# A change to a kernel

A Trainium2 kernel in raw Bass. Each change is traced through the code before it is run; then its result is given, and at the end why.

## The inputs

The reference program's inputs, by name, type and shape:

~~~text
x: float32 [128, 64, 128]
ctx_1024: float32 [128, 64, 128]
mask_1x1xSxS2_if1: int32 [1, 1, 64, 64]
mask_BxS2_if1: int32 [128, 64]
g_xattn: float32 [4]
g_ffn: float32 [4]
L0_xattn_Wq: float32 [128, 128]
L0_xattn_Wk: float32 [128, 128]
L0_xattn_Wv: float32 [128, 128]
L0_xattn_Wp: float32 [128, 128]
L0_xattn_bp: float32 [128]
L0_ffn_ln_gamma: float32 [128]
L0_ffn_ln_beta: float32 [128]
L0_ffn_router_w: float32 [8, 128]
L0_ffn_gate_up_w: float32 [8, 768, 128]
L0_ffn_down_w: float32 [8, 128, 384]
L0_ffn_shared_gate_up_w: float32 [256, 128]
L0_ffn_shared_down_w: float32 [128, 128]
L1_xattn_Wq: float32 [128, 128]
L1_xattn_bq: float32 [128]
L1_xattn_Wk: float32 [128, 128]
L1_xattn_bk: float32 [128]
L1_xattn_Wv: float32 [128, 128]
L1_xattn_bv: float32 [128]
L1_xattn_Wo: float32 [128, 128]
L1_xattn_bo: float32 [128]
L1_ffn_gate_w: float32 [8, 128]
L1_ffn_gate_b: float32 [8]
L1_ffn_rms_w: float32 [8]
L1_ffn_w1: float32 [8, 128, 256]
L1_ffn_b1: float32 [8, 256]
L1_ffn_w2: float32 [8, 256, 128]
L1_ffn_b2: float32 [8, 128]
L2_xattn_w_q: float32 [128, 128]
L2_xattn_w_k: float32 [128, 128]
L2_xattn_w_v: float32 [128, 128]
L2_xattn_w_o: float32 [128, 128]
L2_ffn_weight: float32 [128, 128]
L2_ffn_bias: float32 [128]
L3_xattn_Wq: float32 [16, 128, 8]
L3_xattn_bq: float32 [16, 8]
L3_xattn_Wk: float32 [16, 128, 8]
L3_xattn_bk: float32 [16, 8]
L3_xattn_Wv: float32 [16, 128, 8]
L3_xattn_bv: float32 [16, 8]
L3_xattn_Wo: float32 [128, 128]
L3_xattn_bo: float32 [128]
L3_ffn_router_w: float32 [8, 128]
L3_ffn_w1: float32 [8, 512, 128]
L3_ffn_b1: float32 [8, 512]
L3_ffn_w2: float32 [8, 128, 512]
L3_ffn_b2: float32 [8, 128]
~~~

## The kernel

This version passes the check below. Parts that the changes do not touch are left out, as marked.

~~~python
from contextlib import ExitStack
import numpy as np
import concourse.bass as bass
from concourse import mybir
F32 = mybir.dt.float32
F16 = mybir.dt.float16
BF16 = mybir.dt.bfloat16
F8 = mybir.dt.float8e4
I32 = mybir.dt.int32
ALU = mybir.AluOpType
ACT = mybir.ActivationFunctionType
AX = mybir.AxisListType.X
P = 128
BATCH, SEQ, D = 128, 64, 128
H, DH = 16, 8
TOK = BATCH * SEQ
TILES = TOK // P
LT = 4
CW = LT * P
CHUNKS = TILES // LT
# ... lines 21 to 25 left out
E = 8
EPS = 1e-5
NEG = 1e30
# ... lines 29 to 36 stand in the diff
ATT = [0, 1, 3, 5]
FFP = {1: 2, 2: 4}
GT = 8
NG = TILES // GT
REGION = TOK + 256
# ... lines 42 to 54 stand in the diff
            return ctx.enter_context(nc.sbuf_tensor(name, shape, dt))
        def psum(name, width):
            return ctx.enter_context(nc.psum_tensor(name, [P, width], F32))
        sems = {}
        def sem(name):
            sems[name] = ctx.enter_context(nc.semaphore(name))
            return sems[name]
        x_sb = sb("x_sb", [P, (TILES + LT) * D])
        work = sb("work", [P, 4096])
# ... lines 64 to 74 left out
        wg = w_ffn[:, 0:WBUF * 1156].rearrange("p (b n) -> p b n", b=WBUF)
        mh = work[:, 0:2048].rearrange("p (b n) -> p b n", b=2)
        msg = work[:, 2048:3584].rearrange("p (b n) -> p b n", b=2)
        ctxT = sb("ctxT", [P, 2, CW])
# ... lines 79 to 81 left out
        qT = sb("qT", [P, 2, CW])
        kT = sb("kT", [P, CW])
        kv_rot = sb("kv_rot", [P, CW])
# ... lines 85 to 91 stand in the diff
        mx = sb("mx", [P, H])
        ident = sb("ident", [P, P])
# ... lines 94 to 98 left out
        rows = sb("rows", [1, 4, D])
# ... lines 100 to 112 left out
        b2 = sb("b2", [E, D])
        rw = sb("rw", [P, 3, E])
# ... lines 115 to 122 stand in the diff
        mmv = sb("mmv", [P, GT, 2])
        mrstd = sb("mrstd", [P, 2, GT])
        mlg = sb("mlg", [P, 5, GT * E])
        msel = sb("msel", [P, NG, 2, GT, E], BF16)
        mrk = sb("mrk", [P, 2, GT, E])
        mcol = sb("mcol", [P, 10, GT])
        mask16 = sb("mask16", [P, GT, E], BF16)
# ... lines 130 to 136 stand in the diff
        tcon = sb("tcon", [P, 32 + NB + E * E])
        tn = sb("tn", [P, 4, E])
        tj = sb("tj", [1, 5, NB])
        table = sb("table", [1, NB, 2], I32)
        padrow = sb("padrow", [1, E], I32)
# ... lines 142 to 149 left out
        psX = psum("psX", 512)
# ... lines 151 to 156 left out
        watt_in, wffn_in, mask_in, out_done, x_rest = map(sem, ("watt_in", "wffn_in", "mask_in", "out_done", "x_rest"))
        init, setup, wq_ok, phase_done = map(sem, ("init", "setup", "wq_ok", "phase_done"))
# ... lines 159 to 161 left out
        s_ps, s_max, s_sub, p_ok, t_ps, pt_ok, pv_ps, rd_ok, at_sb = map(
            sem, ("s_ps", "s_max", "s_sub", "p_ok", "t_ps", "pt_ok", "pv_ps", "rd_ok", "at_sb"))
        s_go, ln_d = map(sem, ("s_go", "ln_d"))
        bv_ok, gb_ps, gb_ok, x_b, y_ps, x_up = map(sem, ("bv_ok", "gb_ps", "gb_ok", "x_b", "y_ps", "x_up"))
        m_ok = sem("m_ok")
        FF = {}
        for n in (1,):
            FF[n] = {k: sem(f"{k}{n}") for k in ("up_ps", "act_ok", "dn_ps", "g_done", "r_ps", "r_seq", "r_act", "r_exp")}
        MO = {}
# ... lines 171 to 184 stand in the diff
        CREDITED = [pt_ok, s_sub, t_ps, pv_ps, at_sb, y_ps, x_up, s_ps,
# ... lines 186 to 188 left out
        def val(i, u, per, plus):
            return per * u + plus if i is None else i * (2 * per) + (per * u + plus)
# ... lines 191 to 193 left out
        def xs(i, u, t, n=1):
            if i is None:
                return x_sb[:, (u * LT + t) * D:(u * LT + t + n) * D]
            return x_sb[:, bass.ds(i * (2 * CW) + (u * LT + t) * D, n * D)]
# ... lines 198 to 209 left out
        def v3(ap, n):
            return ap.rearrange("p (a b) -> p a b", a=n)
        block = ctx.enter_context(nc.Block())
        @block.sync
        def _(sp):
            nconst = [0]
            def load(dst, src, s=const_in, **kw):
                sp.dma_start(dst, src, **kw).then_inc(s, 16)
                nconst[0] += s is const_in
# ... lines 219 to 227 left out
            load(rbc[:, :, :], a["rbc"].broadcast_to([P, 4, E]))
            load(bias2[:, :], a["L2_bias"].broadcast_to([P, D]))
# ... lines 230 to 235 stand in the diff
            assert nconst[0] == N_CONST
            sp.wait_ge(init, N_INIT)
            def attention(lay):
# ... lines 239 to 241 left out
                def ctx_load(i, u):
                    if i is None:
                        src = a["ctxT"][:, u * CW:(u + 1) * CW]
                        if u >= 2:
                            v_ready(sp, lay, i, u - 2)
                    else:
                        src = a["ctxT"][:, bass.ds(sp.snap(i * (2 * CW) + u * CW), CW)]
                        v_ready(sp, lay, i, u - 2)
                    sp.dma_start(ctxT[:, u % 2, :], src).then_inc(ctx_in[u % 2], 16)
                def spread_k(i, u):
                    b = u % 2
                    if lay == 0:
                        sp.wait_ge(kt_ok, val(i, u, 1, 1))
                    else:
                        sp.wait_ge(q_ev, val(i, u, QUSES[lay], qbase(lay) + 1))
                    for h in range(H):
                        sp.dma_start(kexp[DH * h:DH * h + DH, b, h % PAIRS, :], kT[DH * h:DH * h + DH, :]).then_inc(kexp_in, 16)
                def masks(i, u):
                    at = slice(u * LT, u * LT + LT) if i is None else bass.ds(sp.snap(i * (2 * LT) + u * LT), LT)
                    sp.wait_ge(m_ok, val(i, u, 1, 1))
# ... lines 262 to 267 stand in the diff
                    load(x_tiles[:, LT:, :], x_dram[:, LT:, :], x_rest)
                spread_k(None, 0)
# ... lines 270 to 272 left out
                ctx_load(None, 2)
# ... lines 274 to 285 stand in the diff
                sp.wait_ge(ctx_in[0], 160 * (lay + 1))
                sp.wait_ge(ctx_in[1], 144 * (lay + 1))
            def experts(lay):
                m = MO[lay]
                sp.wait_ge(m["tab"], 1)
                for x in range(E):
                    row = sp.value_load(padrow[0:1, x:x + 1], min_val=0, max_val=E * REGION - SLOT)
                    sp.dma_start(xg[bass.ds(row, SLOT), :].rearrange("(t p) d -> p t d", p=P),
                                 zeros[:, :, :]).then_inc(pad_done, 16)
                sp.wait_ge(pad_done, 16 * E * (1 + lay // 3))
                sp.wait_ge(m["sc_done"], 16 * 2 * TILES)
                def rows_in(j):
# ... lines 298 to 303 stand in the diff
                    b = j % WBUF
                    if j >= WBUF:
                        sp.wait_ge(m["dn_ps"], j - WBUF + 1)
                        if lay == 3:
                            sp.wait_ge(m["y_ok"], j - WBUF + 1)
                    row = sp.value_load(table[0:1, j, 1:2], min_val=0, max_val=(E - 1) * P)
                    sp.dma_start(wg[:, b, 0:WROW[lay]], a[f"wmoe{lay}"][bass.ds(row, P), :]).then_inc(m[f"wl{b}"], 16)
# ... lines 311 to 313 left out
                for j in range(NB):
                    if j + WBUF < NB:
# ... lines 316 to 328 stand in the diff
            experts(0)
# ... lines 330 to 337 left out
            barrier(sp, 7)
# ... lines 339 to 345 stand in the diff
            for s in CREDITED:
                e.sem_inc(s, K0)
            n_init = [0]
            def fill(ap, v):
                e.memset(ap, v).then_inc(init, 1)
                n_init[0] += 1
# ... lines 352 to 357 left out
            fill(macc[:, :, :, :], 0.0)
# ... lines 359 to 371 stand in the diff
            def ln(ph, i, u):
                n = val(i, u, 1, ph * NP + 1)
                e.wait_ge(ln_mv, n)
                e.tensor_tensor(ve[:, :], mv[:, :, 1], eps[:, :], ALU.add).then_inc(ln_eps, 1)
# ... lines 376 to 403 left out
            def x_bias(lay, i, u):
                if lay == 2:
                    return
# ... lines 407 to 452 stand in the diff
                    turn(i, 2)
# ... lines 454 to 500 left out
            def results_out(lay):
# ... lines 502 to 511 stand in the diff
            barrier(e, 1)
# ... lines 513 to 525 left out
            barrier(e, 8)
# ... lines 527 to 533 stand in the diff
            e.wait_ge(init, N_INIT)
            e.wait_ge(const_in, 16 * N_CONST)
            e.dma_start(xg[E * REGION:, :].rearrange("(t p) d -> p t d", p=P),
                        zeros[:, :, :]).then_inc(zero_done, 16)
            e.activation(tg[:, :], tg[:, :], ACT.Tanh).then_inc(setup, 1)
            def xt(ph, i, u):
                n = val(i, u, 1, ph * NP + 1)
                e.wait_ge(xt_ps, n)
                if i is not None or u >= 2:
# ... lines 543 to 545 left out
                    else:
                        e.wait_ge(FF[1]["up_ps"], val(i, u - 1, sum(GROUPS[1]), K0))
# ... lines 548 to 619 left out
                def turn(i, u):
                    for s in range(LT):
                        if s == 1:
                            q_out(lay, i, u + 1)
                        if s == 3 and (i is not None or u + 2 <= CHUNKS):
                            xt(ATT[lay], i, u + 2)
                        p_high(lay, i, *ahead(u, s, 1))
                        exps(lay, i, *ahead(u, s, 2))
                        if s == 0:
                            v_out(lay, i, u + 1)
                        if s == 2:
                            k_out(lay, i, u + 2)
                    inverse(lay, i, u)
# ... lines 633 to 748 left out
            dispatch(3)
# ... lines 750 to 755 stand in the diff
            e.wait_ge(init, N_INIT)
            e.wait_ge(const_in, 16 * N_CONST)
# ... lines 758 to 868 left out
                def turn(i, u):
                    for s in range(LT):
                        scores(lay, i, *ahead(u, s, 2))
                        if s == 1:
                            q_proj(lay, i, u + 1)
                        if s == 3 and (i is not None or u + 2 <= CHUNKS):
                            ln_t(ATT[lay], i, u + 2)
                        p_turn(lay, i, *ahead(u, s, 1))
                        weigh(lay, i, u, s)
                        if s == 0:
                            v_proj(lay, i, u + 1)
                        if s == 2:
                            k_proj(lay, i, u + 2)
                        if s == 3 and (i is not None or u > 0):
                            out_proj(lay, i, u - 1)
# ... lines 884 to 900 left out
            def dispatch(lay):
                m = MO[lay]
                def turn_x(g, c):
                    n = 2 * g + c
                    if c == 0:
                        e.wait_ge(m["xn"], g + 1)
# ... lines 907 to 913 stand in the diff
                    if c == 0 and g >= 1:
                        e.wait_ge(m["seq"], MSTEPS[lay] * (g - 1) + 2)
                    for t in range(LT):
                        mm = e.matmul(psQ[:, (c * LT + t) * E:(c * LT + t + 1) * E], xT[:, c, t * P:(t + 1) * P],
                                      rw[:, 0 if lay == 0 else 2, :], start=True, stop=True)
                    if c == 1:
                        mm.then_inc(m["r_ps"], 1)
# ... lines 921 to 957 left out
                e.wait_ge(m["seq"], MSTEPS[lay] * NG)
                e.matmul(psO[:, 0:E], ones16[:, :], macc[:, lay // 3, NG % 2, :], start=True, stop=True).then_inc(m["cnt_ps"], 1)
            def experts(lay):
                m, n = MO[lay], HB[lay]
                def turn_x(j):
                    b = j % WBUF
                    e.wait_ge(m[f"xl{b}"], 16 * (j // WBUF + 1))
# ... lines 965 to 971 stand in the diff
                    x = xgT[:, b, :]
                    e.wait_ge(m["wl%d" % (j % WBUF)], 16 * (j // WBUF + 1))
                    e.wait_ge(m["t_sb"], j + 1)
                    if lay == 0:
                        if j >= 2:
                            e.wait_ge(m["h_ok"], j - 1)
# ... lines 978 to 980 left out
                        for k in range(2):
                            mm = e.matmul(psB[b][1][:, k * SLOT:(k + 1) * SLOT], w[:, (3 + k) * P:(4 + k) * P], x,
                                          start=True, stop=True)
                        mm.then_inc(m["up_ps"], 1)
                    else:
                        if j >= 2:
                            e.wait_ge(m["act_ok"], j - 1)
                        for k in range(4):
                            mm = e.matmul(psB[b][0][:, k * SLOT:(k + 1) * SLOT], w[:, k * P:(k + 1) * P], x,
                                          start=True, stop=True)
                            if k % 2 == 1:
                                mm.then_inc(m["up_ps"], 1)
                def down(j):
# ... lines 994 to 1000 stand in the diff
                            mm = e.matmul(psY[:, t * D:(t + 1) * D], mh[:, b, k * SLOT + t * P:k * SLOT + (t + 1) * P],
                                          w[:, d0 + k * D:d0 + (k + 1) * D], start=(k == 0), stop=(k == n - 1),
                                          skip_group_check=True)
                    mm.then_inc(m["dn_ps"], 1)
# ... lines 1005 to 1088 left out
        def _(dve):
# ... lines 1090 to 1143 left out
            def normalise(lay, i, u):
                e.wait_ge(rd_ok, val(i, u, 1, lay * CHUNKS + 1))
                e.wait_ge(y_ps, val(i, u, 1, K0 + lay * CHUNKS))
                e.tensor_tensor(aT[:, :], psO[:, :], rden[:, :], ALU.mult).then_inc(at_sb, 1)
            def x_update(lay, i, u):
# ... lines 1149 to 1151 left out
                e.scalar_tensor_tensor(xs(i, u, 0, LT), psX[:, :], tg[:, lay:lay + 1], xs(i, u, 0, LT),
                                       ALU.mult, ALU.add).then_inc(x_up, 1)
# ... lines 1154 to 1178 stand in the diff
                ln(ATT[lay], None, 1)
                for s in range(2):
                    shift(lay, None, 0, s)
                def turn(i, u):
                    more = i is not None or u + 2 <= CHUNKS
                    for s in range(LT):
                        shift(lay, i, *ahead(u, s, 2))
                        if s == 0:
                            if i is not None or u >= 2:
                                x_update(lay, i, u - 2)
                            if lay == 2:
# ... lines 1190 to 1211 stand in the diff
                return rt[:, k, :].rearrange("p (t x) -> p t x", t=LT)
# ... lines 1213 to 1218 left out
            def dispatch(lay):
                m = MO[lay]
                def per8(k):
                    return mlg[:, k, :].rearrange("p (t x) -> p t x", t=GT)
                def col(k):
                    return mcol[:, k, :].rearrange("p (a b) -> p a b", b=1).broadcast_to([P, GT, E])
                def row(k):
                    return rbc[:, k:k + 1, :].broadcast_to([P, GT, E])
                def stats(g):
# ... lines 1228 to 1230 left out
                    for t in range(GT):
                        mm = e.bn_aggr(mmv[:, t, :], mst[:, t, :])
                    mm.then_inc(m["mv"], 1)
                def apply(g):
                    e.wait_ge(m["rstd"], g + 1)
                    e.wait_ge(m["mv"], g + 1)
                    if g >= 2:
# ... lines 1238 to 1244 stand in the diff
                    k = [MSTEPS[lay] * g]
                    def step(fn, *args):
                        e.wait_ge(m["seq"], k[0])
                        fn(*args).then_inc(m["seq"], 1)
                        k[0] += 1
# ... lines 1250 to 1257 left out
                    for c in range(2):
                        src = per8(2 + c)
                        step(e.tensor_reduce, mcol[:, 3 + c, :], src, AX, ALU.max)
                        if c == 1:
                            step(e.tensor_tensor, mcol[:, 5, :], mcol[:, 4, :], mcol[:, 3, :], ALU.subtract)
                            if lay == 0:
# ... lines 1264 to 1271 stand in the diff
                    e.wait_ge(m["seq"], k[0])
                    if g >= 1:
                        e.wait_ge(m["rank_ps"], g)
                    e.tensor_tensor(mask16[:, :, :], msel[:, g, 0, :, :], msel[:, g, 1, :, :], ALU.add).then_inc(m["seq"], 1)
                    k[0] += 1
                    e.wait_ge(m["seq"], k[0])
                    e.tensor_reduce(mcol[:, 8, :], mask16[:, :, :].rearrange("p t x -> p x t"), AX, ALU.add).then_inc(m["seq"], 1)
# ... lines 1279 to 1283 left out
                def place(g, k):
                    def step(fn, *args):
                        e.wait_ge(m["seq"], k[0])
                        fn(*args).then_inc(m["seq"], 1)
                        k[0] += 1
# ... lines 1289 to 1291 left out
                    for c in range(2):
# ... lines 1293 to 1299 stand in the diff
                        step(e.tensor_scalar, mcol[:, 7, :], mcol[:, 6, :], 1.0, None, ALU.add)
# ... lines 1301 to 1303 left out
                    else:
                        step(e.scalar_tensor_tensor, mcol[:, 7, :], mcol[:, 3, :], 1e-8, mcol[:, 4, :], ALU.add, ALU.add)
                        step(e.reciprocal, mcol[:, 9, :], mcol[:, 7, :])
# ... lines 1307 to 1312 stand in the diff
                    if n >= 2:
# ... lines 1314 to 1335 left out
            def block_table(lay):
                m = MO[lay]
                k = [0]
                def step(fn, *args):
                    if k[0] > 0:
                        e.wait_ge(m["cnt_ps"], 1 + k[0])
                    fn(*args).then_inc(m["cnt_ps"], 1)
                    k[0] += 1
                kk = tcon[:, 0:32].rearrange("p (a b) -> p a b", a=1).broadcast_to([P, E, 32])
                jj = tcon[0:1, 32:32 + NB]
# ... lines 1346 to 1352 stand in the diff
                step(e.tensor_tensor, cmp32, tn[:, 0, :].rearrange("p (a b) -> p a b", b=1).broadcast_to([P, E, 32]),
                     kk, ALU.is_gt)
# ... lines 1355 to 1364 stand in the diff
                step(e.scalar_tensor_tensor, tj[:, 4, :], tj[:, 2, :], float(SLOT), tj[:, 3, :], ALU.mult, ALU.add)
                step(e.tensor_scalar, tj[:, 1, :], tj[:, 4, :], float(E * REGION), None, ALU.min)
                step(e.tensor_scalar, tj[:, 2, :], tj[:, 0, :], float(E - 1), float(P), ALU.min, ALU.mult)
                step(e.tensor_copy, table[:, :, 0], tj[:, 1, :])
                step(e.tensor_copy, table[:, :, 1], tj[:, 2, :])
# ... lines 1370 to 1391 stand in the diff
                    b = j % 2
                    e.wait_ge(m["act_ok"], j + 1)
                    if j >= 2:
                        e.wait_ge(m["dn_ps"], j - 1)
                    e.tensor_tensor(mh[:, b, 2 * SLOT:3 * SLOT], psB[b][0][:, 3 * SLOT:4 * SLOT], msg[:, b, 2 * SLOT:3 * SLOT],
# ... lines 1397 to 1419 stand in the diff
                k = [{0: 0, 1: 3, 2: 7}[part]]
                first = [True]
                def step(fn, *args):
                    if not first[0]:
                        e.wait_ge(f["r_seq"], val(i, u, total, k[0]))
                    first[0] = False
                    fn(*args).then_inc(f["r_seq"], 1)
                    k[0] += 1
# ... lines 1428 to 1514 left out
            barrier(e, 8)
# ... lines 1516 to 1522 stand in the diff
    def arr(name):
# ... lines 1524 to 1533 left out
    order = heads4.transpose(2, 1, 0, 3).reshape(-1)
    back = heads4.transpose(1, 0, 2, 3).reshape(-1)
    def stack(*ms):
        return np.stack(ms, axis=1)
    arrays = {
        "x": arr("x").reshape(TOK, D),
        "ctxT": np.concatenate([arr("ctx_1024").reshape(TOK, D).T, np.zeros((D, 3 * CW), f32)], axis=1),
        "ident": np.eye(P, dtype=f32),
# ... lines 1542 to 1546 left out
        "mask_bk": np.concatenate([arr("mask_BxS2_if1").reshape(TILES, 2, SEQ),
                                   np.ones((2 * LT, 2, SEQ), arr("mask_BxS2_if1").dtype)]).transpose(1, 0, 2)[None],
# ... lines 1549 to 1554 stand in the diff
        "rbc": np.stack([arr("L1_ffn_gate_b"), arr("L1_ffn_rms_w"), E - np.arange(E, dtype=f32),
# ... lines 1556 to 1596 left out
~~~

## The check

Each version is built for the chip and then run in the instruction-level simulator with its race detector on. The run must end, and the outputs must be finite and agree with the reference within bounds. A version can fail by a data race, a semaphore race, a deadlock, NaN or inf, wrong values, a read of memory that it has not written, or a refusal by the build. The simulator fills memory that was never written with NaN and refuses most reads of bytes that still belong to an earlier tile.

## Change 1, to the kernel above

~~~diff
--- before.py
+++ after.py
@@ -29,8 +29,8 @@
 ATTN_SCALE = 1.0 / float(np.sqrt(np.float32(DH)))
 GROUPS = {1: [2 * E]}
 K0 = 4
-N_CONST = 18
-N_INIT = 18
+N_CONST = 19
+N_INIT = 21
 RSTEPS = {1: 13}
 REXP = {1: (7,)}
 QUSES = [5, 3, 3, 3]
@@ -42,13 +42,14 @@
 SLOT = 256
 NB = 2 * TOK // SLOT + E
 XROWS = E * REGION + SLOT
-YROWS = NB * SLOT
+YROWS = 2 * TOK + 2
+XW = D + 4
 HB = {0: 3, 3: 4}
 WROW = {0: 1152, 3: 1156}
-MSTEPS = {0: 29, 3: 30}
+MSTEPS = {0: 31, 3: 32}
 WBUF = 3
 def program(nc, a, out):
-    xg = nc.dram_tensor("xg", (XROWS, D), F32, kind="Internal").ap()
+    xg = nc.dram_tensor("xg", (XROWS, XW), F32, kind="Internal").ap()
     yg = nc.dram_tensor("yg", (YROWS, D), F32, kind="Internal").ap()
     with ExitStack() as ctx:
         def sb(name, shape, dt=F32):
@@ -85,7 +86,7 @@
         v32 = sb("v32", [P, CW])
         v2 = sb("v2", [P, 2, 2 * LT, 256])
         ones2 = sb("ones2", [P, 2, 32])
-        zeros = sb("zeros", [P, 2, D])
+        zeros = sb("zeros", [P, 2, XW])
         gbo = sb("gbo", [P, D])
         aT = sb("aT", [P, CW])
         rden = sb("rden", [P, CW])
@@ -115,8 +116,16 @@
         rbc = sb("rbc", [P, 4, E])
         rt = sb("rt", [P, 12, LT * E])
         rs = sb("rs", [P, 8, LT])
-        gio = sb("gio", [P, 2, 2 * LT, D])
-        xin = sb("xin", [P, WBUF, 2, D])
+        gio = sb("gio", [P, 2, GT, XW])
+        yin = [gio[:, b, :, :].rearrange("p t d -> p (t d)")[:, 0:2 * CW].rearrange("p (t c d) -> p t c d", t=LT, c=2)
+               for b in range(2)]
+        yfin = [work[:, b * 2 * CW:(b + 1) * 2 * CW].rearrange("p (t c d) -> p t c d", t=LT, c=2) for b in range(4)]
+        xin = sb("xin", [P, WBUF, 2, XW])
+        yidx = sb("yidx", [P, WBUF, 2], I32)
+        yflag = sb("yflag", [P, 2, 2, 2])
+        ygate = sb("ygate", [P, WBUF, 2])
+        eb = sb("eb", [P, 2, NB])
+        tokc = sb("tokc", [P, TILES])
         ysb = sb("ysb", [P, WBUF, 2, D])
         xgT = sb("xgT", [P, 2, SLOT])
         mst = sb("mst", [P, GT, 6])
@@ -130,7 +139,6 @@
         macc = sb("macc", [P, 2, 2, E], BF16)
         mpos = sb("mpos", [P, NG, 2, GT])
         posi = sb("posi", [P, NG, 2, GT], I32)
-        gts = sb("gts", [P, NG, 2, GT])
         tri = sb("tri", [P, P])
         tri16 = sb("tri16", [P, P], BF16)
         ones16 = sb("ones16", [P, P], BF16)
@@ -171,14 +179,14 @@
         for n in (0, 3):
             MO[n] = {k: sem(f"m_{k}{n}") for k in (
                 "mv", "ve", "rstd", "xn", "xt_ps", "xt_sb", "r_ps", "seq", "exp", "rank_ps", "sc_done",
-                "cnt_ps", "tab", "yrow", "t_ps", "t_sb", "up_ps", "act_ok", "h_ok", "dn_ps", "y_ok",
-                "g_in", "c_ok")}
+                "cnt_ps", "tab", "t_ps", "t_sb", "up_ps", "act_ok", "h_ok", "dn_ps", "y_ok",
+                "row", "y2", "b_ok", "c_ok")}
             for k in range(WBUF):
                 MO[n][f"xl{k}"] = sem(f"m_xl{k}_{n}")
                 MO[n][f"wl{k}"] = sem(f"m_wl{k}_{n}")
                 MO[n][f"ys{k}"] = sem(f"m_ys{k}_{n}")
-            for k in range(2):
-                MO[n][f"gi{k}"] = sem(f"m_gi{k}_{n}")
+            for k in range(4):
+                MO[n][f"yi{k}"] = sem(f"m_yi{k}_{n}")
         su_ps, su_act, su_h, sd_ps, su_x = map(sem, ("su_ps", "su_act", "su_h", "sd_ps", "su_x"))
         zero_done, pad_done = map(sem, ("zero_done", "pad_done"))
         q8_ok, q16_ok, f_ps, f16_ok, fb_ok, x_f = map(sem, ("q8_ok", "q16_ok", "f_ps", "f16_ok", "fb_ok", "x_f"))
@@ -230,6 +238,7 @@
             load(wqs[:, 0, :], a["L2_w"])
             load(tri[:, :], a["tri"])
             load(tcon[:, :], a["tcon"].broadcast_to([P, 32 + NB + E * E]))
+            load(tokc[:, :], a["tokc"])
             load(tg[:, :], a["gates"].broadcast_to([P, 8]))
             for b in range(2):
                 load(m_int[b * SEQ:(b + 1) * SEQ, 0, 0, :], a["mask_qk"])
@@ -262,6 +271,19 @@
                     for b in range(2):
                         src = a["mask_bk"][:, b, at, :]
                         sp.dma_start(m_int[:, b, :, :], src.broadcast_to([P, LT, SEQ])).then_inc(mask_in, 16)
+                def y_load(i, u):
+                    m = MO[0]
+                    if i is None:
+                        src = yg[u * 2 * CW:(u + 1) * 2 * CW, :]
+                        if u >= 2:
+                            sp.wait_ge(m["c_ok"], u - 1)
+                    else:
+                        src = yg[bass.ds(sp.snap(i * (4 * CW) + u * 2 * CW), 2 * CW), :]
+                        sp.wait_ge(m["c_ok"], val(i, u, 1, -1))
+                    sp.dma_start(yin[u % 2], src.rearrange("(t p c) d -> p t c d", p=P, c=2)).then_inc(m[f"yi{u % 2}"], 16)
+                if lay == 1:
+                    y_load(None, 0)
+                    y_load(None, 1)
                 ctx_load(None, 0)
                 ctx_load(None, 1)
                 if lay == 0:
@@ -274,12 +296,21 @@
                 spread_k(None, 1)
                 if lay in (0, 1):
                     load_ffn()
-                with sp.Fori(0, CHUNKS // 2) as i:
-                    for u in range(2):
-                        ctx_load(i, u + 3)
-                        if lay == 2:
-                            masks(i, u + 2)
-                        spread_k(i, u + 2)
+                def turn(i, u):
+                    ctx_load(i, u + 3)
+                    if lay == 1 and u + 3 < CHUNKS:
+                        y_load(i, u + 3)
+                    if lay == 2:
+                        masks(i, u + 2)
+                    spread_k(i, u + 2)
+                if lay == 1:
+                    y_load(None, 2)
+                with sp.Fori(0, CHUNKS // 2 - (2 if lay == 1 else 0)) as i:
+                    turn(i, 0)
+                    turn(i, 1)
+                if lay == 1:
+                    for u in range(CHUNKS - 4, CHUNKS):
+                        turn(None, u)
                 sp.wait_ge(kexp_in, 16 * H * NK * (lay + 1))
                 if lay == 2:
                     sp.wait_ge(mask_in, 32 * NK)
@@ -298,6 +329,7 @@
                     b = j % WBUF
                     if j >= WBUF:
                         sp.wait_ge(m["t_ps"], j - WBUF + 1)
+                        sp.wait_ge(m["row"], 4 * (j - WBUF + 1))
                     row = sp.value_load(table[0:1, j, 0:1], min_val=0, max_val=E * REGION)
                     sp.dma_start(xin[:, b, :, :], xg[bass.ds(row, SLOT), :].rearrange("(t p) d -> p t d", p=P))                        .then_inc(m[f"xl{b}"], 16)
                 def weights_in(j):
@@ -316,13 +348,13 @@
                         rows_in(j + WBUF)
                     if j + WBUF < NB:
                         weights_in(j + WBUF)
-            def store():
-                out_t = out.rearrange("(t p) d -> p t d", p=P)
+            def results_in():
+                m = MO[3]
                 for u in range(CHUNKS):
-                    sp.wait_ge(MO[3]["c_ok"], u + 1)
-                    sp.dma_start(out_t[:, u * LT:(u + 1) * LT, :],
-                                 x_sb[:, u * CW:(u + 1) * CW].rearrange("p (t d) -> p t d", d=D)).then_inc(out_done, 16)
-                sp.wait_ge(out_done, 16 * CHUNKS)
+                    if u >= 4:
+                        sp.wait_ge(m["c_ok"], u - 3)
+                    sp.dma_start(yfin[u % 4], yg[u * 2 * CW:(u + 1) * 2 * CW, :].rearrange("(t p c) d -> p t c d", p=P, c=2))\
+                        .then_inc(m[f"yi{u % 4}"], 16)
             attention(0)
             barrier(sp, 0)
             barrier(sp, 1)
@@ -339,7 +371,7 @@
             barrier(sp, 8)
             experts(3)
             barrier(sp, 9)
-            store()
+            results_in()
         @block.gpsimd
         def _(pool):
             e = pool
@@ -359,13 +391,16 @@
             for b in range(2):
                 fill(kexp[:, b, :, :], 0.0)
                 fill(v2[:, b, :, :], 0.0)
-            fill(zeros[:, :, :], 0.0)
+            fill(zeros[:, :, 0:D], 0.0)
+            fill(zeros[:, :, D:D + 1], -1.0)
+            fill(zeros[:, :, D + 1:D + 2], float(2 * TOK + 1))
+            fill(zeros[:, :, D + 2:], 0.0)
             fill(ones2[:, :, :], 0.0)
-            e.wait_ge(init, 13)
+            e.wait_ge(init, 16)
             for par in range(2):
                 for hi in range(2):
                     fill(ones2[64 * par:64 * par + 64, hi, 16 * hi + DH * par:16 * hi + DH * par + DH], 1.0)
-            e.wait_ge(init, 17)
+            e.wait_ge(init, 20)
             e.drain().then_inc(init, 1)
             n_init[0] += 1
             assert n_init[0] == N_INIT
@@ -407,46 +442,34 @@
                 e.wait_ge(ln_xn, val(i, u, 1, ATT[lay] * NP + 1))
                 e.tensor_tensor(v3(xs(i, u, 0, LT), LT), v3(xs(i, u, 0, LT), LT),
                                 gbo[:, :].rearrange("p (a d) -> p a d", a=1).broadcast_to([P, LT, D]), ALU.add).then_inc(x_b, 1)
-            def gather(lay, u):
-                m = MO[lay]
-                if u >= 2:
-                    e.wait_ge(m["c_ok"], u - 1)
-                for c in range(2):
-                    for t in range(LT):
-                        e.indirect_dma_start(
-                            out=gio[:, u % 2, c * LT + t, :], out_offset=None, in_=yg,
-                            in_offset=bass.IndirectOffsetOnAxis(
-                                ap=posi[:, u // 2, c, (u % 2) * LT + t:(u % 2) * LT + t + 1], axis=0),
-                            bounds_check=YROWS - 1).then_inc(m[f"gi{u % 2}"], 16)
+            def y_sum(i, u):
+                m = MO[0]
+                e.wait_ge(m[f"yi{u % 2}"], 16 * (u // 2 + 1) if i is None else i * 16 + 16 * (u // 2 + 1))
+                e.tensor_tensor(yin[u % 2][:, :, 0, :], yin[u % 2][:, :, 0, :], yin[u % 2][:, :, 1, :], ALU.add)\
+                    .then_inc(m["y2"], 1)
             def attention(lay):
                 if lay == 0:
                     rope_k(None, 0)
                 if lay == 1:
-                    gather(0, 0)
-                    gather(0, 1)
+                    y_sum(None, 0)
+                    y_sum(None, 1)
                 ln(ATT[lay], None, 0)
                 if lay == 0:
                     rope_v(None, 0)
                     rope_k(None, 1)
                 ln(ATT[lay], None, 1)
-                if lay == 1:
-                    gather(0, 2)
                 if lay != 2:
                     e.wait_ge(gb_ok, lay - lay // 3 + 1)
                 def turn(i, u):
                     if lay == 0:
                         rope_v(i, u + 1)
+                    if lay == 1 and u + 2 < CHUNKS:
+                        y_sum(i, u + 2)
                     if i is not None or u + 2 <= CHUNKS:
                         ln(ATT[lay], i, u + 2)
                     x_bias(lay, i, u)
                     if lay == 0:
                         rope_k(i, u + 2)
-                    if lay == 1 and u + 3 < CHUNKS:
-                        gather(0, u + 3)
-                if lay == 1:
-                    for u in range(CHUNKS):
-                        turn(None, u)
-                    return
                 turn(None, 0)
                 turn(None, 1)
                 with e.Fori(0, (CHUNKS - 4) // 2) as i:
@@ -502,10 +525,13 @@
                 m = MO[lay]
                 for j in range(NB):
                     e.wait_ge(m["y_ok"], j + 1)
-                    e.dma_start(yg[j * SLOT:(j + 1) * SLOT, :].rearrange("(t p) d -> p t d", p=P), ysb[:, j % WBUF, :, :])\
-                        .then_inc(m[f"ys{j % WBUF}"], 16)
+                    b = j % WBUF
+                    for t in range(2):
+                        e.indirect_dma_start(out=yg, out_offset=bass.IndirectOffsetOnAxis(ap=yidx[:, b, t:t + 1], axis=0),
+                                             in_=ysb[:, b, t, :], in_offset=None, bounds_check=YROWS - 1)\
+                            .then_inc(m[f"ys{b}"], 16)
                 for b in range(WBUF):
-                    e.wait_ge(m[f"ys{b}"], 16 * (NB // WBUF))
+                    e.wait_ge(m[f"ys{b}"], 32 * (NB // WBUF))
             attention(0)
             barrier(e, 0)
             dispatch(0)
@@ -527,7 +553,9 @@
             results_out(3)
             barrier(e, 9)
             for u in range(CHUNKS):
-                gather(3, u)
+                y = yfin[u % 4]
+                e.wait_ge(MO[3][f"yi{u % 4}"], 16 * (u // 4 + 1))
+                e.tensor_tensor(y[:, :, 0, :], y[:, :, 0, :], y[:, :, 1, :], ALU.add).then_inc(MO[3]["y2"], 1)
         @block.scalar
         def _(act):
             e = act
@@ -750,6 +778,12 @@
             barrier(e, 8)
             experts(3)
             barrier(e, 9)
+            out_t = out.rearrange("(t p) d -> p t d", p=P)
+            for u in range(CHUNKS):
+                e.wait_ge(MO[3]["c_ok"], u + 1)
+                e.dma_start(out_t[:, u * LT:(u + 1) * LT, :],
+                            x_sb[:, u * CW:(u + 1) * CW].rearrange("p (t d) -> p t d", d=D)).then_inc(out_done, 16)
+            e.wait_ge(out_done, 16 * CHUNKS)
         @block.tensor
         def _(pe):
             e = pe
@@ -907,7 +941,7 @@
                     if n >= 1:
                         e.wait_ge(m["xt_sb"], n)
                     for t in range(LT):
-                        mm = e.transpose(psX[:, t * P:(t + 1) * P], gio[:, g % 2, c * LT + t, :], ident[:, :])
+                        mm = e.transpose(psX[:, t * P:(t + 1) * P], gio[:, g % 2, c * LT + t, 0:D], ident[:, :])
                     mm.then_inc(m["xt_ps"], 1)
                 def route(g, c):
                     e.wait_ge(m["xt_sb"], 2 * g + c + 1)
@@ -965,7 +999,7 @@
                     if j >= 1:
                         e.wait_ge(m["t_sb"], j)
                     for t in range(2):
-                        mm = e.transpose(psX[:, t * P:(t + 1) * P], xin[:, b, t, :], ident[:, :])
+                        mm = e.transpose(psX[:, t * P:(t + 1) * P], xin[:, b, t, 0:D], ident[:, :])
                     mm.then_inc(m["t_ps"], 1)
                 def up(j):
                     b, w = j % 2, wg[:, j % WBUF, :]
@@ -994,7 +1028,7 @@
                     b, w = j % 2, wg[:, j % WBUF, :]
                     e.wait_ge(m["h_ok" if lay == 0 else "act_ok"], j + 1)
                     if j >= 1:
-                        e.wait_ge(m["y_ok"], j)
+                        e.wait_ge(m["y_ok" if lay == 0 else "b_ok"], j)
                     d0 = 2 * n * P if lay == 0 else n * P
                     for t in range(2):
                         for k in range(n):
@@ -1154,25 +1188,23 @@
             def masks(i, u):
                 e.wait_ge(mask_in, val(i, u, 32, 32))
                 e.tensor_scalar(negm[:, u % 2], m_int[:, :, :, :], 0.0, -NEG, ALU.is_equal, ALU.mult).then_inc(m_ok, 1)
-            def combine(lay, u):
-                m = MO[lay]
-                e.wait_ge(m[f"gi{u % 2}"], 16 * 2 * LT * (u // 2 + 1))
-                for c in range(2):
-                    if c == 1:
-                        e.drain()
-                    for t in range(LT):
-                        t8 = (u % 2) * LT + t
-                        mm = e.scalar_tensor_tensor(xs(None, u, t), gio[:, u % 2, c * LT + t, :],
-                                                    gts[:, u // 2, c, t8:t8 + 1], xs(None, u, t), ALU.mult, ALU.add)
-                mm.then_inc(m["c_ok"], 1)
-                if lay == 0:
-                    e.wait_ge(m["c_ok"], u + 1)
+            def combine(i, u):
+                m = MO[0]
+                e.wait_ge(m["y2"], val(i, u, 1, 1))
+                e.tensor_tensor(v3(xs(i, u, 0, LT), LT), v3(xs(i, u, 0, LT), LT), yin[u % 2][:, :, 0, :], ALU.add)\
+                    .then_inc(m["c_ok"], 1)
+                e.wait_ge(m["c_ok"], val(i, u, 1, 1))
+            def combine_out(u):
+                m = MO[3]
+                e.wait_ge(m["y2"], u + 1)
+                e.tensor_tensor(v3(xs(None, u, 0, LT), LT), v3(xs(None, u, 0, LT), LT), yfin[u % 4][:, :, 0, :], ALU.add)\
+                    .then_inc(m["c_ok"], 1)
             def attention(lay):
                 if lay == 2:
                     masks(None, 0)
                 if lay == 1:
-                    combine(0, 0)
-                    combine(0, 1)
+                    combine(None, 0)
+                    combine(None, 1)
                 ln(ATT[lay], None, 0)
                 if lay == 0:
                     e.wait_ge(x_rest, 16)
@@ -1190,22 +1222,18 @@
                                 masks(i, u + 1)
                         if s == 1 and more:
                             if lay == 1 and u + 2 < CHUNKS:
-                                combine(0, u + 2)
+                                combine(i, u + 2)
                             ln_stats(i, u + 2)
                         if s == 2 and more:
                             ln_apply(ATT[lay], i, u + 2)
                     normalise(lay, i, u)
-                if lay == 1:
-                    for u in range(CHUNKS):
-                        turn(None, u)
-                else:
-                    turn(None, 0)
-                    turn(None, 1)
-                    with e.Fori(0, (CHUNKS - 4) // 2) as i:
-                        turn(i, 2)
-                        turn(i, 3)
-                    turn(None, CHUNKS - 2)
-                    turn(None, CHUNKS - 1)
+                turn(None, 0)
+                turn(None, 1)
+                with e.Fori(0, (CHUNKS - 4) // 2) as i:
+                    turn(i, 2)
+                    turn(i, 3)
+                turn(None, CHUNKS - 2)
+                turn(None, CHUNKS - 1)
                 x_update(lay, None, CHUNKS - 2)
                 x_update(lay, None, CHUNKS - 1)
             def r4(k):
@@ -1238,7 +1266,7 @@
                         e.wait_ge(m["sc_done"], 16 * 2 * GT * (g - 1))
                         e.wait_ge(m["xt_ps"], 2 * (g - 1))
                     for t in range(GT):
-                        mm = e.tensor_scalar(gio[:, g % 2, t, :], xs(None, 2 * g, t), mmv[:, t, 0:1],
+                        mm = e.tensor_scalar(gio[:, g % 2, t, 0:D], xs(None, 2 * g, t), mmv[:, t, 0:1],
                                              mrstd[:, g % 2, t:t + 1], ALU.subtract, ALU.mult)
                     mm.then_inc(m["xn"], 1)
                 def pick(g):
@@ -1264,8 +1292,10 @@
                                 assert k[0] == MSTEPS[lay] * g + 13
                         step(e.tensor_tensor, per8(4), src, col(3 + c), ALU.is_equal)
                         step(e.tensor_tensor, per8(4), per8(4), row(2), ALU.mult)
-                        step(e.tensor_reduce, mcol[:, 7, :], per8(4), AX, ALU.max)
-                        step(e.tensor_tensor, msel[:, g, c, :, :], per8(4), col(7), ALU.is_equal)
+                        best = gio[:, g % 2, :, D] if c == 0 else mcol[:, 7, :]
+                        step(e.tensor_reduce, best, per8(4), AX, ALU.max)
+                        step(e.tensor_tensor, msel[:, g, c, :, :], per8(4),
+                             best.rearrange("p (a b) -> p a b", b=1).broadcast_to([P, GT, E]), ALU.is_equal)
                         if c == 0:
                             step(e.scalar_tensor_tensor, mlg[:, 3, :], msel[:, g, 0, :, :].rearrange("p t x -> p (t x)"), -4.0,
                                  mlg[:, 2, :], ALU.mult, ALU.add)
@@ -1293,7 +1323,8 @@
                         step(e.tensor_tensor, mrk[:, c, :, :], per8(4), msel[:, g, c, :, :], ALU.mult)
                     step(e.tensor_reduce, mpos[:, g, :, :], mrk[:, :, :, :], AX, ALU.add)
                     step(e.tensor_copy, posi[:, g, :, :], mpos[:, g, :, :])
-                    t1, t2 = gts[:, g, 0, :], gts[:, g, 1, :]
+                    step(e.tensor_copy, gio[:, g % 2, :, D + 1], tokc[:, g * GT:(g + 1) * GT])
+                    t1, t2 = mcol[:, 0, :], gio[:, g % 2, :, D + 3]
                     gain = tg[:, 4 + lay:5 + lay]
                     if lay == 0:
                         e.wait_ge(m["exp"], 2 * g + 2)
@@ -1307,6 +1338,7 @@
                         step(e.tensor_scalar, mcol[:, 9, :], mcol[:, 9, :], gain, None, ALU.mult)
                         step(e.tensor_tensor, t1, mcol[:, 9, :], mcol[:, 3, :], ALU.mult)
                         step(e.tensor_tensor, t2, mcol[:, 9, :], mcol[:, 4, :], ALU.mult)
+                    step(e.tensor_tensor, gio[:, g % 2, :, D + 2], t1, t2, ALU.subtract)
                     assert k[0] == MSTEPS[lay] * (g + 1), (lay, k[0] - MSTEPS[lay] * g)
                 def shared_mul(n):
                     e.wait_ge(su_act, n + 1)
@@ -1346,7 +1378,7 @@
                 low = tcon[:, 32 + NB:].rearrange("p (a b) -> p a b", a=E)
                 cmp32 = ctxT[:, 0, 0:32 * E].rearrange("p (a b) -> p a b", a=E)
                 sq = aT[:, 0:E * E].rearrange("p (a b) -> p a b", a=E)
-                ge = qT[0:1, :, :].rearrange("p a n -> p (a n)")[:, 0:NB * E].rearrange("p (a b) -> p a b", a=NB)
+                ge = qT[:, :, :].rearrange("p a n -> p (a n)")[:, 0:NB * E].rearrange("p (a b) -> p a b", a=NB)
                 gn = ctxT[0:1, :, :].rearrange("p a n -> p (a n)")[:, 0:NB * E].rearrange("p (a b) -> p a b", a=NB)
                 e.wait_ge(m["cnt_ps"], 1)
                 step(e.tensor_copy, tn[:, 0, :], psO[:, 0:E])
@@ -1355,10 +1387,12 @@
                 step(e.tensor_reduce, tn[:, 1, :], cmp32, AX, ALU.add)
                 step(e.tensor_tensor, sq, tn[:, 1:2, :].broadcast_to([P, E, E]), low, ALU.mult)
                 step(e.tensor_reduce, tn[:, 2, :], sq, AX, ALU.add)
-                step(e.tensor_tensor, ge, tn[0:1, 2:3, :].broadcast_to([1, NB, E]),
-                     jj.rearrange("p (a b) -> p a b", b=1).broadcast_to([1, NB, E]), ALU.is_le)
-                step(e.tensor_tensor, gn, ge, tn[0:1, 1:2, :].broadcast_to([1, NB, E]), ALU.mult)
-                step(e.tensor_reduce, tj[:, 0, :], ge, AX, ALU.add)
+                step(e.tensor_tensor, ge, tn[:, 2:3, :].broadcast_to([P, NB, E]),
+                     tcon[:, 32:32 + NB].rearrange("p (a b) -> p a b", b=1).broadcast_to([P, NB, E]), ALU.is_le)
+                step(e.tensor_tensor, gn, ge[0:1], tn[0:1, 1:2, :].broadcast_to([1, NB, E]), ALU.mult)
+                step(e.tensor_reduce, eb[:, 0, :], ge, AX, ALU.add)
+                step(e.tensor_scalar, eb[:, 1, :], eb[:, 0, :], -1.0, float(E), ALU.mult, ALU.add)
+                step(e.tensor_copy, tj[:, 0, :], eb[0:1, 0, :])
                 step(e.tensor_reduce, tj[:, 1, :], gn, AX, ALU.add)
                 step(e.tensor_tensor, tj[:, 2, :], jj, tj[:, 1, :], ALU.subtract)
                 step(e.tensor_scalar, tj[:, 3, :], tj[:, 0, :], float(REGION), None, ALU.mult)
@@ -1370,22 +1404,6 @@
                 step(e.tensor_tensor, padrow[:, :], tn[0:1, 0, :], rbc[0:1, 3, :], ALU.add)
                 e.wait_ge(m["cnt_ps"], 1 + k[0])
                 e.drain().then_inc(m["tab"], 1)
-            def result_rows(lay):
-                m = MO[lay]
-                prod = ctxT[:, :, :].rearrange("p a n -> p (a n)").rearrange("p (n x) -> p n x", x=E)
-                off = aT[:, 0:NG * 2 * GT]
-                e.tensor_tensor(tn[:, 0, :], tn[:, 2, :], tn[:, 1, :], ALU.subtract).then_inc(m["yrow"], 1)
-                e.wait_ge(m["yrow"], 1)
-                e.scalar_tensor_tensor(tn[:, 3, :], tn[:, 0, :], float(SLOT), rbc[:, 3, :], ALU.mult, ALU.subtract)                    .then_inc(m["yrow"], 1)
-                e.wait_ge(m["yrow"], 2)
-                e.tensor_tensor(prod, msel[:, :, :, :, :].rearrange("p g c t x -> p (g c t) x"),
-                                tn[:, 3:4, :].broadcast_to([P, NG * 2 * GT, E]), ALU.mult).then_inc(m["yrow"], 1)
-                e.wait_ge(m["yrow"], 3)
-                e.tensor_reduce(off, prod, AX, ALU.add).then_inc(m["yrow"], 1)
-                e.wait_ge(m["yrow"], 4)
-                e.wait_ge(m["sc_done"], 16 * 2 * TILES)
-                e.tensor_tensor(posi[:, :, :, :].rearrange("p g c t -> p (g c t)"),
-                                mpos[:, :, :, :].rearrange("p g c t -> p (g c t)"), off, ALU.add).then_inc(m["yrow"], 1)
             def experts(lay):
                 m, n = MO[lay], HB[lay]
                 def gate(j):
@@ -1397,23 +1415,40 @@
                                     ALU.mult)
                     e.tensor_tensor(mh[:, b, 0:2 * SLOT], psB[b][1][:, :], msg[:, b, 0:2 * SLOT], ALU.mult)\
                         .then_inc(m["h_ok"], 1)
+                def rows(j):
+                    b = j % WBUF
+                    flag, part = yflag[:, j % 2, 0, :], yflag[:, j % 2, 1, :]
+                    e.wait_ge(m[f"xl{b}"], 16 * (j // WBUF + 1))
+                    if j >= WBUF:
+                        e.wait_ge(m[f"ys{b}"], 32 * (j // WBUF))
+                    e.tensor_tensor(flag, xin[:, b, :, D], eb[:, 1, j:j + 1].broadcast_to([P, 2]), ALU.is_equal).then_inc(m["row"], 1)
+                    e.wait_ge(m["row"], 4 * j + 1)
+                    e.tensor_tensor(yidx[:, b, :], xin[:, b, :, D + 1], flag, ALU.subtract).then_inc(m["row"], 1)
+                    e.tensor_tensor(part, xin[:, b, :, D + 2], flag, ALU.mult).then_inc(m["row"], 1)
+                    e.wait_ge(m["row"], 4 * j + 3)
+                    e.tensor_tensor(ygate[:, b, :], xin[:, b, :, D + 3], part, ALU.add).then_inc(m["row"], 1)
                 def result(j):
+                    b = j % WBUF
                     e.wait_ge(m["dn_ps"], j + 1)
-                    if j >= WBUF:
-                        e.wait_ge(m[f"ys{j % WBUF}"], 16 * (j // WBUF))
+                    e.wait_ge(m["row"], 4 * j + 4)
                     y = psY[:, 0:2 * D].rearrange("p (t d) -> p t d", t=2)
+                    gate_ = ygate[:, b, :].rearrange("p (t d) -> p t d", d=1).broadcast_to([P, 2, D])
                     if lay == 0:
-                        e.tensor_copy(ysb[:, j % WBUF, :, :], y).then_inc(m["y_ok"], 1)
+                        e.tensor_tensor(ysb[:, b, :, :], y, gate_, ALU.mult).then_inc(m["y_ok"], 1)
                     else:
-                        e.wait_ge(m["wl%d" % (j % WBUF)], 16 * (j // WBUF + 1))
-                        e.tensor_tensor(ysb[:, j % WBUF, :, :], y, wg[:, j % WBUF, 1028:1156].rearrange(
-                            "p (a d) -> p a d", a=1).broadcast_to([P, 2, D]), ALU.add).then_inc(m["y_ok"], 1)
-                result_rows(lay)
+                        e.wait_ge(m["wl%d" % b], 16 * (j // WBUF + 1))
+                        e.tensor_tensor(ysb[:, b, :, :], y, wg[:, b, 1028:1156].rearrange(
+                            "p (a d) -> p a d", a=1).broadcast_to([P, 2, D]), ALU.add).then_inc(m["b_ok"], 1)
+                        e.wait_ge(m["b_ok"], j + 1)
+                        e.tensor_tensor(ysb[:, b, :, :], ysb[:, b, :, :], gate_, ALU.mult).then_inc(m["y_ok"], 1)
+                rows(0)
                 for j in range(NB):
                     if lay == 0:
                         gate(j)
                     if j >= 1:
                         result(j - 1)
+                    if j + 1 < NB:
+                        rows(j + 1)
                 result(NB - 1)
             def gating(i, u, part):
                 f, total = FF[1], RSTEPS[1]
@@ -1516,7 +1551,7 @@
             experts(3)
             barrier(e, 9)
             for u in range(CHUNKS):
-                combine(3, u)
+                combine_out(u)
 def kernel(**inputs):
     import concourse.bacc as bacc
     from concourse.bass_utils import run_bass_kernel_spmd
@@ -1549,6 +1584,7 @@
         "rows": np.stack([arr("L0_xattn_bp"), arr("L1_xattn_bo"), np.zeros(D, f32), arr("L3_xattn_bo")])[None],
         "b2": arr("L1_ffn_b2"),
         "tri": np.triu(np.ones((P, P), f32), 1),
+        "tokc": 2 * np.arange(TOK, dtype=f32).reshape(TILES, P).T + 1,
         "tcon": np.concatenate([np.arange(32, dtype=f32) * SLOT, np.arange(NB, dtype=f32),
                                 np.tril(np.ones((E, E), f32)).reshape(-1)])[None, :],
         "rw": stack(t("L0_ffn_router_w"), t("L1_ffn_gate_w"), t("L3_ffn_router_w")),
~~~

### Trace

1. The hunks in order.
- N_CONST goes 18→19, N_INIT 18→21, YROWS becomes 16386, XW=132, MSTEPS 31/32, and `xg` rows widen to XW.
- `zeros`, `gio` and `xin` widen. `yin` lies over `gio` and `yfin` over `work`. New buffers: `yidx`, `yflag`, `ygate`, `eb`, `tokc`. `gts` goes.
- Semaphores `yrow`, `g_in`, `gi*` go; `row`, `y2`, `b_ok`, `yi0..3` come.
- SP: a `tokc` load, `y_load`, a split layer-1 loop, a `row` wait in `rows_in`, and `results_in` for `store`.
- Pool: four fills for `zeros`, `y_sum` for `gather`, a Fori in layer 1, scatters of `ysb` into `yg`, and final sums.
- ACT stores the output. PE slices 0:D and waits `b_ok` in `down`.
- DVE: new `combine`/`combine_out`, layer-1 Fori, extra columns in `pick`/`place`, `eb` in `block_table`, no `result_rows`, `rows(j)`, gated `result`.
- Host: `tokc`.

2. Constants. `load(tokc...)` uses the default `const_in`, one more: 19. One fill becomes four, +3: waits 13→16 and 17→20, and the drain makes 21. The four `zeros` slices are disjoint: 0:128, 128, 129, 130:132. All are covered before `init` reaches 21, so a NaN in the new columns is excluded.

3. Shapes. One `gio` half holds 8*132=1056 words; `yin` takes 1024 as 4x2x128. `work` is 4096 = 4*1024 for `yfin`. SBUF growth per partition: gio 256, xin 96, zeros 32, yidx 24, yflag 32, ygate 24, eb 576, tokc 256, less gts 512, giving 784 bytes. The total cannot be formed. Semaphores grow by 3 for each of two layers; the named ones stay well under the 256 that the Trainium skill's overview gives, though some declarations are left out.

4. Row numbering. `tokc[p,tile]` = 2*(128*tile+p)+1. The reader takes `yg[u*1024:...]` as `(t p c) d`, row 1024u+256t+2p+c, which is 2*token+c. `yidx` = D+1 column minus flag: 2*token for first choice, 2*token+1 otherwise. Both rows are read and summed, so each token's two experts fill exactly its two rows. Fp32 is exact at this size, and the I32 output receives whole numbers.

5. Does the flag mean "first choice"? `best` is the max of equal*row(2), and row 2 of `rbc` is E-x, so column D is E-x for the first expert. `eb[:,0,j]` counts experts whose cumulative end is <= j, hence the expert of block j; `eb[:,1,j]` = 8 minus it. Equality holds exactly for the first choice. The gate is D+3 + flag*(D+2) = t2+(t1-t2) = t1, or t2. Pads hold -1, never equal to 0..8, index 16385, gate 0. `bounds_check` is 16385, in range.

6. Step counts. `place` adds the `tokc` copy and the subtract: 29→31, 30→32. `pick` keeps its number of steps, so the +13 assertion holds. In `block_table` the added steps are self-numbered through `k`, and `tab` follows the last one. `ge` spans 576 of 1024 columns of `qT`, now on 128 partitions; `tn` has all partitions because the ones-matrix matmul gives every partition the sums. `gn` uses `ge[0:1]`, shape [1,72,8], legal.

7. Can column D..D+3 be scattered too early? Pool's dispatch wait is left out, as is its `in_` slice. A wait at the group's end is safe; an earlier one is not. This stays open. Reuse of a `gio` half is closed: `apply(g)` waits `sc_done` for g-2 before any column of that half is written. `t1` is now `mcol[:, 0, :]`; no printed line uses column 0 for anything else, but the left-out `ve` lines cannot be checked.

8. `rows(j)`. j=0: waits `xl0`>=16; `row` goes 1, then 2 and 3, wait 3, then 4. `result(0)` waits 4. j=3: `xl0`>=32, `ys0`>=32, which means both scatters of block 0 have landed, so `yidx[0]` and `ysb[0]` are free. The next pair on `ys0` is issued only after `y_ok`>=4, which follows that wait, so no foreign increments meet it. j=71: b=2, `ys2`>=32*23. The final wait is 32*24=768 per buffer, 24 blocks each. `yflag[j%2]` is rewritten two blocks later, after `row` has passed 4j+5, hence after its readers.

9. Deadlock among the same. SP `rows_in(j+3)` needs `t_ps`>=j+1 and `row`>=4(j+1), that is rows(j). DVE runs rows(j) in iteration j-1, after result(j-2), needing `dn_ps`>=j-1, whose weights are prefetched. rows(j) needs scatter j-3, whose `y_ok` came from result(j-3), earlier. No cycle appears. Layer 3: `down(j)` waits `b_ok`>=j, the last PSUM reader of `psY`; the weights slot waits `y_ok`, later than the bias read. The in-place multiply waits `b_ok`, honouring the VectorE page's warning on same-engine read-after-write.

10. Layer 1, SP. Prologue chunks 0,1,2; Fori of 6 trips gives 3..14; tail turn 12 gives 15. Context loads: 3+12+4=19, ten even (160) and nine odd (144), as the waits demand. `y_load` in trip i=0,u=3: `c_ok`>=2, combine(1) done, rows from 3*1024. i=5,u=4: chunk 14, `c_ok`>=13.

11. Layer 1, Pool and DVE. `y_sum(i,4)` waits 16i+48, chunk 2i+4; i=0 means third load on `yi0`, correct. i=5,u=5 is chunk 15, 80+48=128 on `yi1`, its eighth load. `combine(i,4)` waits `y2`>=2i+5. Could SP block before feeding Pool? `y_load(None,2)` wants `c_ok`>=1, which needs only chunk 0. For turn n, chunk n+2 is loaded in SP turn n-1 after V of chunk n, projected in PE turn n-1, slot 0, and after combine(n). Both precede DVE turn n. The chain advances.

12. Tail. `results_in`: u=4 waits `c_ok`>=1; `yi0`>=32 before the second sum. `work` is free after barrier 9. ACT waits `c_ok`>=u+1 per chunk and ends on 256. The scatters into `yg` are waited on before Pool passes the barrier.

13. Pad rows. Blocks beyond the last used one, and tails, all scatter to row 16385; several names in one DMA, and DMAs in flight for blocks j and j+1 as well. The DMA page warns that duplicated indices leave one writer's data. No reader takes row 16385: reads stop at 16383, and all written values are 0 times finite numbers. Values are therefore safe. Whether the detector counts write against write on that unread row by actual address cannot be read from these lines; it is a real B risk.

14. Weighing. Counts, rows, gates and buffer reuse agree. The riskiest new access is the scatter from `ysb` by `yidx`, closed for reuse by `e.wait_ge(m[f"ys{b}"], 32 * (j // WBUF))` and for readiness by `e.wait_ge(m["y_ok"], j + 1)`. Leftover risks are the shared dump row, the unseen scatter wait, and `mcol` column 0. The forecast is a pass.

Verdict before the run: it passes the check (chance of passing: 72 in 100).

### Result

The version failed with a data race.

~~~text
RaceCondition: Single-core race (core 0)
WRITE(yg) without proper synchronization with prior op WRITE(yg) that updates m_ys1_0 to 80, but this WRITE only waited on m_ys1_0 >= 64. Both are SDMA packets (numbered per (queue, engine) ring, over the whole run, in the order their producers registered them): prior is packets on SWDGE queue 0 (qPoolDynamic) engines 6,7,8,9,10,11,12,13,14,15 (#142 on engine 0); current is packets on SWDGE queue 0 (qPoolDynamic) engines 0,1,2,3,4,5,6,7,8,9,10,11,12,13,14,15 (#143 on engine 0): the two DMAs spray these bytes over their engines differently (or the simulator does not know which engine moves whic [cut]
Prior Instruction I-6159 :  PL DMACopy out=[dt.float32@yg_set:[[128, 16386], [1, 128]]] in=[dt.float32@ysb_set+256:[[768, 128], [1, 128]], dt.int32@yidx_set+2:[[6, 128], [1, 1]], R[Pool_val_16385_6157]] queue=qPoolDynamic mode=Copy oob_is_err=True cce_op=AluOpType.bypass single_packet=False ant_dge_precooked=False  update:S[m_ys1_0]+=16
Current Instruction I-6162 :  PL DMACopy out=[dt.float32@yg_set:[[128, 16386], [1, 128]]] in=[dt.float32@ysb_set+384:[[768, 128], [1, 128]], dt.int32@yidx_set+3:[[6, 128], [1, 1]], R[Pool_val_16385_6160]] queue=qPoolDynamic mode=Copy oob_is_err=True cce_op=AluOpType.bypass single_packet=False ant_dge_precooked=False  update:S[m_ys1_0]+=16
~~~

## Trying a fix

Step 13 names it. Prior I-6159 (`yidx_set+2`, to 80) and current I-6162 (`+3`) are one block's halves, ordered only to 64; padded rows in both target 16385. Every scatter that can be in flight needs its own dump rows. The message is cut.

~~~diff
--- before.py
+++ after.py
@@ -43,5 +43,5 @@
 NB = 2 * TOK // SLOT + E
 XROWS = E * REGION + SLOT
-YROWS = 2 * TOK + 2
+YROWS = 2 * TOK + 6 * SLOT
 XW = D + 4
 HB = {0: 3, 3: 4}
@@ -123,5 +123,5 @@
         xin = sb("xin", [P, WBUF, 2, XW])
         yidx = sb("yidx", [P, WBUF, 2], I32)
-        yflag = sb("yflag", [P, 2, 2, 2])
+        yflag = sb("yflag", [P, 2, 3, 2])
         ygate = sb("ygate", [P, WBUF, 2])
         eb = sb("eb", [P, 2, NB])
@@ -330,5 +330,5 @@
                     if j >= WBUF:
                         sp.wait_ge(m["t_ps"], j - WBUF + 1)
-                        sp.wait_ge(m["row"], 4 * (j - WBUF + 1))
+                        sp.wait_ge(m["row"], 5 * (j - WBUF + 1))
                     row = sp.value_load(table[0:1, j, 0:1], min_val=0, max_val=E * REGION)
                     sp.dma_start(xin[:, b, :, :], xg[bass.ds(row, SLOT), :].rearrange("(t p) d -> p t d", p=P))                        .then_inc(m[f"xl{b}"], 16)
@@ -394,5 +394,5 @@
             fill(zeros[:, :, 0:D], 0.0)
             fill(zeros[:, :, D:D + 1], -1.0)
-            fill(zeros[:, :, D + 1:D + 2], float(2 * TOK + 1))
+            fill(zeros[:, :, D + 1:D + 2], float(4 * TOK))
             fill(zeros[:, :, D + 2:], 0.0)
             fill(ones2[:, :, :], 0.0)
@@ -1423,13 +1423,16 @@
                         e.wait_ge(m[f"ys{b}"], 32 * (j // WBUF))
                     e.tensor_tensor(flag, xin[:, b, :, D], eb[:, 1, j:j + 1].broadcast_to([P, 2]), ALU.is_equal).then_inc(m["row"], 1)
-                    e.wait_ge(m["row"], 4 * j + 1)
-                    e.tensor_tensor(yidx[:, b, :], xin[:, b, :, D + 1], flag, ALU.subtract).then_inc(m["row"], 1)
+                    dest = yflag[:, j % 2, 2, :]
+                    e.scalar_tensor_tensor(dest, tokc[:, 2 * b:2 * b + 2], float(2 * TOK), xin[:, b, :, D + 1],
+                                           ALU.add, ALU.min).then_inc(m["row"], 1)
+                    e.wait_ge(m["row"], 5 * j + 2)
+                    e.tensor_tensor(yidx[:, b, :], dest, flag, ALU.subtract).then_inc(m["row"], 1)
                     e.tensor_tensor(part, xin[:, b, :, D + 2], flag, ALU.mult).then_inc(m["row"], 1)
-                    e.wait_ge(m["row"], 4 * j + 3)
+                    e.wait_ge(m["row"], 5 * j + 4)
                     e.tensor_tensor(ygate[:, b, :], xin[:, b, :, D + 3], part, ALU.add).then_inc(m["row"], 1)
                 def result(j):
                     b = j % WBUF
                     e.wait_ge(m["dn_ps"], j + 1)
-                    e.wait_ge(m["row"], 4 * j + 4)
+                    e.wait_ge(m["row"], 5 * j + 5)
                     y = psY[:, 0:2 * D].rearrange("p (t d) -> p t d", t=2)
                     gate_ = ygate[:, b, :].rearrange("p (t d) -> p t d", d=1).broadcast_to([P, 2, D])
~~~

Padded rows now go to 2*TOK + `tokc[:, 2*b + t]`, distinct over partition, half and buffer, at most YROWS - 1; a buffer's rows recur only after its `ys` wait. Real indices stay below 16384, so `min` leaves them alone. The new step makes five `row` counts a block, changed at all four waits. `yflag` grows by 16 bytes per partition. The remaining risk is a fault later in the run, such as the new layer-1 loops or final sums. Chance of passing: 77 in 100.

The patched version passed the check.

The run confirms that separate dump rows remove the race, and no second fault shows; the patched version was not run on a chip. The patch cures the fault for the check and adds no wait between scatters, so their overlap stays. It gives up 1534 more rows of `yg`, 16 bytes of `yflag` per partition and one more VectorE instruction per block. No other printed place shows the same slip.

## Why change 1 failed

The DMA page of the Trainium skill gives the rule: the writes of two DMAs on one queue are not ordered, only the full completion count orders them, and the destination indices of one scatter must be unique. Before the change, `results_out` stored block j to `yg[j * SLOT:(j + 1) * SLOT, :]`, padded rows included. Within one layer no two stores shared a row, so none had to wait for another.

On a chip. Only the checker objects to this; by the code and the pages no harm to the result on a chip follows (not run).

The trace in hindsight. Step 13 had the fault in hand and let it go: "Whether the detector counts write against write on that unread row by actual address cannot be read from these lines". It reasoned that an unread row makes values safe, then treated that as nearly making the version safe. The check fails on two unordered writes to the same DRAM, whether or not anything reads it, and the cited DMA page gives no order between the writes.

It also spoke of blocks j and j+1. The nearer pair is the two scatters inside one block, visible in `for t in range(2):` with no wait. An expert whose last block has at least 129 pads puts one destination in both halves.

Step 14 then ranked this beside unseen lines and forecast a pass. Its other open points, the dispatch scatter's wait and `mcol` column 0, are not touched by the patch, and the patched version passed.

To carry over. Where scatters carry padded rows, check that the pads get distinct destinations within one DMA, and that two DMAs which name the same row are ordered, as by a wait for the first one's full completion count between them; a dump row that nobody reads still races in this check.
